# Macaron block: ternary gated feed-forward, selective state-space scan, second feed-forward

A Trainium2 kernel in raw Bass, and a series of changes to it. Each change is traced through the code, then its result is given.

The kernel handles 4096 tokens in 16 chunks of 256, with a software pipeline of phases `fill`, `first`, `loop`, `last` and `drain`. Each phase runs 32 slots, and `SLOTS` says which job PE starts in which slot, so one phase mixes work for the previous, present and next chunk. PE fills rotating PSUM pairs; ScalarE and VectorE drain them a fixed number of slots later, while one state-space step per slot runs through `exps`, `u_times_b`, `scan_of` and `states_T`. The convolution keeps its input in `cin`, its history in `hist` and its sum in `xc`. Order between engines rests on counting semaphores, most of whose targets are computed from the chunk, the half, the step or the job.

## The inputs

The reference program's inputs, by name, type and shape:

~~~text
L0_attn_resid: float32 [4, 1024, 512]
L0_attn_norm_w: float32 [512]
L0_attn_W_skip: float32 [512, 1024]
L0_attn_W_in: float32 [512, 1024]
L0_attn_conv_w: float32 [4, 1, 1024]
L0_attn_conv_b: float32 [1024]
L0_attn_W_delta_1: float32 [1024, 128]
L0_attn_W_delta_2: float32 [128, 1024]
L0_attn_b_delta_2: float32 [1024]
L0_attn_W_B: float32 [1024, 16]
L0_attn_W_C: float32 [1024, 16]
L0_attn_A_log: float32 [1024, 16]
L0_attn_W_D: float32 [1024]
L0_attn_W_out: float32 [1024, 512]
L0_ffn_W_up: float32 [2048, 512]
L0_ffn_W_gate: float32 [2048, 512]
L0_ffn_W_down: float32 [512, 2048]
~~~

## The kernel

This version passes the check below. Parts that the changes do not touch are left out, as marked.

~~~python
import numpy as np
import concourse.bass as bass
from concourse import mybir
from contextlib import ExitStack
P = 128
D, E, F, N, DD = 512, 1024, 2048, 16, 128
B, L = 4, 1024
TAPS = 4
TOK = B * L
CH = 256
TB = CH // P
NCH = TOK // CH
CPB = L // CH
DB, EB, FB = D // P, E // P, F // P
HE = EB // 2
CONV_STEPS = 2 + (TAPS - 1) * HE
STEPS = 2 * N
PAIRS = FB // 2
XSLOTS = 4
EPS = 1e-5
TEPS = 1e-8
XN_SCALE = 1024.0
HID_SCALE = 2.0 ** -24
PARTS = {"OM": EB, "DN1": FB, "DN2": FB, "SK_0": HE, "SK_1": HE, "IN_0": HE, "IN_1": HE}
PLANES = 4
BBS = STEPS // PLANES
SLOTS = [
    ["D2_1", "T1", ("OM", 0, 1)],
    ["YT_1", "BB_1", ("OM", 1, 3)],
    ["UG1_0", ("OM", 3, 4)],
    [("OM", 4, 7)],
    [("OM", 7, 8), "UG1_1"],
    ["BB_2", "UG1_2"],
    ["UG1_3"],
    ["UG1_4"],
    ["UG1_5"],
    ["BB_3", "UG1_6"],
    ["UG1_7"],
    [("DN1", 0, 6)],
    ["T2", ("DN1", 6, 11)],
    ["BB_4", ("DN1", 11, 16)],
    [("SK_0", 0, 3)],
    [("SK_0", 3, 4), ("SK_1", 0, 2)],
    [("SK_1", 2, 4), "Tp"],
    ["BB_5", "UG2_0"],
    ["YT_0", ("IN_0", 0, 3)],
    [("IN_0", 3, 4), "UG2_1"],
    ["UG2_2"],
    ["BB_6", ("IN_1", 0, 2)],
    [("IN_1", 2, 4)],
    ["UG2_3"],
    ["UG2_4"],
    ["BB_7", "UG2_5"],
    ["D1", "BC"],
    ["UG2_6"],
    ["D2_0", "UG2_7"],
    ["BB_0", ("DN2", 0, 5)],
    [("DN2", 5, 11)],
    [("DN2", 11, 16)],
]
SLOTS = [[j if isinstance(j, tuple) else (j, 0, 1) for j in jobs] for jobs in SLOTS]
PREV = {"YT_1", "OM", "T2", "DN2"} | {f"UG2_{p}" for p in range(PAIRS)}
THIS = {"D2_1", "SK_0", "SK_1", "YT_0"} | {f"BB_{q}" for q in range(1, BBS)}
NEXT = {"T1", "DN1", "Tp", "IN_0", "IN_1", "D1", "BC", "D2_0", "BB_0"} | {f"UG1_{p}" for p in range(PAIRS)}
ORDER = []
START_OF, SLOT_OF = {}, {}
PAIR_OF = {}
NPAIR = 3
NEXT_LN = 28
# ... lines 70 to 82 left out
PHASES = {"fill": NEXT, "first": THIS | NEXT, "loop": PREV | THIS | NEXT, "last": PREV | THIS, "drain": PREV}
JOBS = {(ph, p): [n for n in ORDER if n in has and PAIR_OF[n] == p] for ph, has in PHASES.items() for p in range(NPAIR)}
# ... lines 85 to 95 left out
def ffn_run(ph, i, kind):
    if ph == "fill":
        return 0
    if ph == "first":
        return 1
    return 2 * i + (kind - 1) if ph == "loop" else (2 * NCH - 2 if ph == "last" else 2 * NCH - 1)
def ln_run(ph, i, kind):
    if ph in ("fill", "first"):
        return {"fill": 0, "first": 2}[ph] + {"1": 0, "p": 1, "n": 2}[kind]
    if ph == "loop":
        return 3 * i + {"1": 1, "2": 2, "p": 3, "n": 4}[kind]
    return 3 * NCH - 1 + (0 if ph == "last" else 1)
def rstd_run(ph, i, kind):
    if ph in ("fill", "first"):
        return {"fill": 0, "first": 1}[ph] + {"1": 0, "n": 1}[kind]
    if ph == "loop":
        return 2 * i + {"1": 0, "2": 1, "n": 2}[kind]
    return 2 * NCH - 1 + (0 if ph == "last" else 1)
def need(eng, sem, value):
    if isinstance(value, int) and value <= 0:
        return
    eng.wait_ge(sem, value)
def macaron_kernel(nc, resid, norm_w, W_skip, W_in, conv_w, conv_b, W_delta_1, W_delta_2, b_delta_2, W_B, W_C,
                   A_log, W_D, W_out, W_up, W_gate, W_down, out):
    f32, f16, f8, i32 = mybir.dt.float32, mybir.dt.float16, mybir.dt.float8e4, mybir.dt.int32
    ACT = mybir.ActivationFunctionType
    ALU = mybir.AluOpType
    AX = mybir.AxisListType
# ... lines 124 to 126 left out
    with ctx:
        def sb(name, shape, dt=f32, where=ctx):
            return where.enter_context(nc.sbuf_tensor(name, shape, dt))
        def sem(name):
            return ctx.enter_context(nc.semaphore(name))
# ... lines 132 to 140 left out
        NV = DB + TAPS * EB + 3 * EB
# ... lines 142 to 196 left out
        ps = ctx.enter_context(nc.psum_tensor("ps", [P, 8, 512], f32))
# ... lines 198 to 228 left out
        NQ = 6
        QB = 4
        block = ctx.enter_context(nc.Block())
        def phases(eng, run):
            run("fill", -1)
            run("first", 0)
            with eng.Fori(1, NCH - 1) as i:
                run("loop", i)
            run("last", NCH - 1)
            run("drain", NCH)
        def at_slot(names, lag):
            table = {}
            for name in ORDER:
                if name in names:
                    table.setdefault(SLOT_OF[name] + lag, []).append(name)
            return table
        @block.sync
        def _(sp):
            sp.dma_start(vrow[0:DB, :], norm_w.rearrange("(r p) -> r p", p=P)).then_inc(vec_loaded, 16)
            o = DB
            sp.dma_start(vrow[o:o + TAPS * EB, :], conv_w.rearrange("k o (r p) -> (k o r) p", p=P)).then_inc(vec_loaded, 16)
            o += TAPS * EB
            for v in (conv_b, b_delta_2, W_D):
                sp.dma_start(vrow[o:o + EB, :], v.rearrange("(r p) -> r p", p=P)).then_inc(vec_loaded, 16)
                o += EB
            sp.dma_start(wraw[0][:, :].rearrange("p (f d) -> p f d", d=D),
# ... lines 255 to 269 left out
            def load_x(c):
                sp.wait_ge(x_loaded, 16 * c)
                sp.dma_start(xs[:, bass.ds(c % XSLOTS, 1), :, :].rearrange("p s t d -> p (s t) d"),
                             x_dram[bass.ds(c, 1)].rearrange("s p t d -> p (s t) d")).then_inc(x_loaded, 16)
            def store(ph, i):
                pr, before = job_no(ph, i, "DN2")
                sp.wait_ge(pair_used[pr], before + 1)
                sp.sem_inc(sp_go, 1)
                sp.dma_start(out_dram[bass.ds(i - 1, 1)].rearrange("s p t d -> p (s t) d"),
                             xs[:, bass.ds((i - 1) % XSLOTS, 1), :, :].rearrange("p s t d -> p (s t) d")
                             ).then_inc(out_stored, 16)
                sp.wait_ge(out_stored, 16 * i)
                sp.sem_inc(sp_go, 1)
# ... lines 283 to 300 left out
        def _(pool):
            def go():
                pool.sem_inc(pool_go, 1)
# ... lines 304 to 315 left out
            pool.wait_ge(a_exp, 1)
            pl.tensor_scalar(a_neg[:, :, :], a_neg[:, :, :], -1.0, None, ALU.mult).then_inc(a_done, 1)
            pool.wait_ge(vec_step, 2)
            pool.wait_ge(q_saved, NQ * QB)
            pl.memset(abar[:, :, :, 0], 0.0).then_inc(abar_zero, 1)
            pool.wait_ge(dve_const, B + 3)
            def u_times_b(ph, i, s):
                S, half, n = STEPS * i + s, s // N, s % N
                if s % PLANES == 0 and s:
                    pr, before = job_no(ph, i, f"BB_{s // PLANES}")
                    need(pool, pair_used[pr], before + 1)
                if n == 0:
                    need(pool, u_ready, 2 * i + half + 1)
                need(pool, hT_ready, 2 * S - 2)
                if ph != "last" or s < 2:
                    need(pool, carry_saved, S - 1)
                go()
                pl.tensor_copy(h[:, s % 2, :, 0], carry[:, HE * s:HE * (s + 1)])
                pl.tensor_tensor(h[:, s % 2, :, 1:], u[:, half * HE:(half + 1) * HE, :],
                                 bb[:, (s // PLANES) % 2, s % PLANES:s % PLANES + 1, :].broadcast_to([P, HE, CH]),
                                 ALU.mult).then_inc(ub_ready, 1)
            def planes_0(ph, i):
                pr, before = job_no(ph, i, "BB_0")
                need(pool, pair_used[pr], before + 1)
                go()
            def rstd(ph, i, kind):
                r = rstd_run(ph, i, kind)
                need(pool, ln_moments, TB * ln_run(ph, i, kind) + TB)
                pl.tensor_tensor(rt[:, 0, :], mv[:, :, 1], eps_c[:, :], ALU.add).then_inc(rstd_step, 1)
                need(pool, rstd_step, 3 * r + 1)
                pl.tensor_tensor(rt[:, 1, :], rt[:, 0, :], mhalf_c[:, :], ALU.pow).then_inc(rstd_step, 1)
                need(pool, rstd_step, 3 * r + 2)
                pl.tensor_tensor(rt[:, 2, :], rt[:, 1, :], scale_c[:, :], ALU.mult).then_inc(rstd_step, 1)
            def rms(ph, i):
                k = i + 1
                need(pool, ln_moments, TB * ln_run(ph, i, "p") + TB)
                pl.tensor_tensor(rt[:, 0, :], mv[:, :, 1], eps_c[:, :], ALU.add).then_inc(rms_step, 1)
                need(pool, rms_step, 6 * k + 1)
                pl.tensor_tensor(rt[:, 1, :], rt[:, 0, :], mhalf_c[:, :], ALU.pow).then_inc(rms_step, 1)
                need(pool, rms_step, 6 * k + 2)
                pl.tensor_tensor(rt[:, 3, :], rt[:, 1, :], rt[:, 1, :], ALU.mult).then_inc(rms_step, 1)
                need(pool, rms_step, 6 * k + 3)
                pl.tensor_tensor(rt[:, 4, :], rt[:, 3, :], mv[:, :, 1], ALU.mult).then_inc(rms_step, 1)
                need(pool, rms_step, 6 * k + 4)
                pl.tensor_tensor(rt[:, 3, :], rt[:, 4, :], eps_c[:, :], ALU.add).then_inc(rms_step, 1)
                need(pool, rms_step, 6 * k + 5)
                pl.tensor_tensor(rt[:, 5, :], rt[:, 3, :], mhalf_c[:, :], ALU.pow).then_inc(rms_step, 1)
            def x12(ph, i):
                k = i + 1
                need(pool, xn_ready, TB * ln_run(ph, i, "p") + TB)
                go()
                slot = k % XSLOTS
                pl.tensor_tensor(xs[:, slot, :, :], xs[:, slot, :, :], xn[:, :, :], ALU.add).then_inc(x12_ready, 1)
            def hidden_low(ph, i, kind, p):
                g = PAIRS * ffn_run(ph, i, kind) + p
                need(pool, hh_ready, g + 1)
                pl.tensor_tensor(hl[:, 2 * p:2 * p + 2, :], act[:, p % 2, :].rearrange("q (f t) -> q f t", f=2),
                                 hh[:, 2 * p:2 * p + 2, :], ALU.subtract).then_inc(hl_ready, 1)
            def u_of(c, half):
                need(pool, delta_ready, 2 * c + half + 1)
                need(pool, xc_ready, 2 * c + half + 1)
                pl.tensor_tensor(u[:, half * HE:(half + 1) * HE, :], delta[:, half * HE:(half + 1) * HE, :],
                                 xc[:, half * HE:(half + 1) * HE, :], ALU.mult).then_inc(u_ready, 1)
            def x_times_d(i):
                need(pool, z_ready, 2 * i)
                need(pool, xc_ready, 2 * i + 2)
                go()
                pl.tensor_tensor(xw[:, :, :], xc[:, HE:, :], wd[:, HE:].unsqueeze(2).broadcast_to([P, HE, CH]),
                                 ALU.mult).then_inc(xw_ready, 1)
            hl_at = at_slot([f"UG{k}_{p}" for k in (1, 2) for p in range(PAIRS)], 2)
            def run(ph, i):
                has = PHASES[ph]
                scan = "SK_0" in has
                for s in range(STEPS + 2):
                    if scan and s < STEPS:
                        u_times_b(ph, i, s)
                    if s == SLOT_OF["D2_1"] + 2 and scan:
                        u_of(i, 1)
                    if s == SLOT_OF["OM"] + 1 and "OM" in has:
                        rstd(ph, i, "2")
                    for name in hl_at.get(s, ()):
                        if name in has:
                            hidden_low(ph, i, int(name[2]), int(name[4]))
                    if s == SLOT_OF["DN1"] + 1 and "DN1" in has:
                        rms(ph, i)
                    if s == SLOT_OF["DN1"] + 2 and "DN1" in has:
                        x12(ph, i)
                    if s == SLOT_OF["YT_1"] + 3 and scan:
                        x_times_d(i)
                    if s == NEXT_LN and "T1" in has:
                        rstd(ph, i, "n")
                    if s == SLOT_OF["D2_0"] + 2 and "D2_0" in has:
                        u_of(i + 1, 0)
                    if s == SLOT_OF["BB_0"] + 2 and "BB_0" in has:
                        planes_0(ph, i)
            rstd("fill", -1, "1")
            phases(pool, run)
        @block.scalar
        def _(sc):
            ac = nc.scalar
            junk = ps[:, 0:4, :].rearrange("p a b -> p (a b)")
            for m in range(3):
                sc.wait_ge(raw_loaded[m], 16)
                for q in range(4):
                    if 4 * m + q:
                        sc.wait_ge(abs_ready, 4 * m + q)
                    ac.activation(junk, wraw[m][:, q * F:(q + 1) * F], ACT.Abs,
                                  accum_out=asum[:, m, q:q + 1]).then_inc(abs_ready, 1)
            sc.wait_ge(alog_loaded, 16)
            ac.activation(a_neg[:, :, :], a_neg[:, :, :], ACT.Exp).then_inc(a_exp, 1)
            def save_q(hb):
                m, part = hb // 2, hb % 2
                for b in range(QB):
                    sc.wait_ge(qt_ready, QB * hb + b + 1)
                    src = ps[:, 4 + b, :].bitcast(f16)
                    if m < 2:
# ... lines 432 to 437 left out
            for hb in range(NQ):
                save_q(hb)
            sc.wait_ge(vec_step, 2)
            sc.wait_ge(a_done, 1)
            sc.wait_ge(abar_zero, 1)
            sc.wait_ge(q_saved, NQ * QB)
            def exps(ph, i, s):
                S, half, n = STEPS * i + s, s // N, s % N
                if n == 0:
                    need(sc, delta_ready, 2 * i + half + 1)
                need(sc, scanned, S - 1)
                for e in range(HE):
                    k = half * HE + e
                    ins = ac.activation(abar[:, s % 2, e, 1:], delta[:, k, :], ACT.Exp, scale=a_neg[:, k, n:n + 1])
                ins.then_inc(abar_ready, 1)
            def ready(ph, i, name):
                pr, before = job_no(ph, i, name)
                need(sc, pair_ready[pr], before + 1)
                return pr, pair[pr]
            def flat(pp):
                return pp.rearrange("p a b -> p (a b)")
            def x_high(ph, i, kind):
                pr, pp = ready(ph, i, f"T{kind}")
                ac.activation(xh[:, :, :].rearrange("p d t -> p (d t)"), flat(pp), ACT.Copy).then_inc(xh_ready, 1)
            def tanh_up(ph, i, kind, p):
                g = PAIRS * ffn_run(ph, i, kind) + p
                need(sc, hl_ready, g - 1)
                pr, pp = ready(ph, i, f"UG{kind}_{p}")
                ac.activation(act[:, p % 2, :], pp[:, 0, :], ACT.Tanh, scale=tanh_sc[:, 0:1]).then_inc(tanh_ready, 1)
            def hidden_high(ph, i, kind, p):
                pr, before = job_no(ph, i, f"UG{kind}_{p}")
                need(sc, pair_used[pr], before + 1)
                ac.activation(hh[:, 2 * p:2 * p + 2, :], act[:, p % 2, :].rearrange("q (f t) -> q f t", f=2),
                              ACT.Copy).then_inc(hh_ready, 1)
            def x_norm_T(ph, i):
                pr, pp = ready(ph, i, "Tp")
                for d in range(DB):
                    ins = ac.activation(xrT[:, d, :], flat(pp)[:, d * CH:(d + 1) * CH], ACT.Copy, scale=nw[:, d:d + 1])
                ins.then_inc(pair_used[pr], 1)
            def conv_in(ph, i, half):
                need(sc, conv_step, CONV_STEPS * (2 * (i + 1) + half))
                need(sc, x12_ready, i + 2)
                pr, pp = ready(ph, i, f"IN_{half}")
                ac.activation(cin[:, :, TAPS - 1:], flat(pp).rearrange("p (e t) -> p e t", e=HE), ACT.Copy)
                if half == 0:
                    need(sc, z_ready, 2 * i + 1)
                else:
                    need(sc, xw_ready, i + 1)
                for e in range(HE):
                    b = half * HE + e
                    w = cw[:, (TAPS - 1) * EB + b:(TAPS - 1) * EB + b + 1]
                    ins = ac.activation(xc[:, b, :], flat(pp)[:, e * CH:(e + 1) * CH], ACT.Identity, scale=w, bias=cb[:, b:b + 1])
                ins.then_inc(pair_used[pr], 1)
            def conv_tanh(i, half):
                c = i + 1
                need(sc, conv_step, CONV_STEPS * (2 * c + half + 1))
                need(sc, xc_ready, 2 * c + half)
                ac.activation(tmp_h, xc[:, half * HE:(half + 1) * HE, :], ACT.Tanh).then_inc(ctanh_ready, 1)
            def delta_rank(ph, i):
                pr, pp = ready(ph, i, "D1")
                ac.activation(d1[:, :], pp[:, 0, 0:CH], ACT.Copy).then_inc(pair_used[pr], 1)
            def b_and_c(ph, i):
                need(sc, c_copied, i + 1)
                pr, pp = ready(ph, i, "BC")
                ac.activation(bcn[:, :, :], pp[:, 0, 0:TB * 2 * N].rearrange("p (t n) -> p t n", t=TB),
                              ACT.Copy).then_inc(pair_used[pr], 1)
            def softplus(ph, i, half):
                c = i + 1 if half == 0 else i
                g = 4 * (2 * c + half)
                pr, pp = ready(ph, i, f"D2_{half}")
                for e in range(HE):
                    b = half * HE + e
                    ins = ac.activation(delta[:, b, :], flat(pp)[:, e * CH:(e + 1) * CH], ACT.Identity, bias=b2[:, b:b + 1])
                ins.then_inc(pair_used[pr], 1)
                need(sc, pair_used[pr], job_no(ph, i, f"D2_{half}")[1] + 1)
                v = delta[:, half * HE:(half + 1) * HE, :]
                ac.activation(tmp_h, v, ACT.Abs).then_inc(sp_step, 1)
                need(sc, sp_step, 3 * (2 * c + half) + 1)
                ac.activation(tmp_h, tmp_h, ACT.Exp, scale=-1.0).then_inc(sp_step, 1)
                need(sc, sp_step, 3 * (2 * c + half) + 2)
                ac.activation(tmp_h, tmp_h, ACT.Ln, bias=1.0).then_inc(sp_step, 1)
            def planes(ph, i, q):
                c = i + 1 if q == 0 else i
                need(sc, ub_ready, STEPS * c + PLANES * (q - 1))
                pr, pp = ready(ph, i, f"BB_{q}")
                ac.activation(bb[:, q % 2, :, :].rearrange("p n t -> p (n t)"), flat(pp), ACT.Copy).then_inc(pair_used[pr], 1)
            def skip_tanh(ph, i, half):
                pr, pp = ready(ph, i, f"SK_{half}")
                ac.activation(gz[:, half * HE:(half + 1) * HE, :].rearrange("p e t -> p (e t)"), flat(pp), ACT.Tanh,
                              scale=0.5).then_inc(gtanh_ready, 1)
            ug = [f"UG{k}_{p}" for k in (1, 2) for p in range(PAIRS)]
            hh_at = at_slot(ug, 2)
            def run(ph, i):
                has = PHASES[ph]
                scan = "SK_0" in has
                def after(name, lag, s):
                    return name in has and s == SLOT_OF[name] + lag
                if scan:
                    exps(ph, i, 0)
                for s in range(STEPS + 3):
                    if scan and s + 1 < STEPS:
                        exps(ph, i, s + 1)
                    for name in ORDER:
                        if not after(name, 1, s):
                            continue
                        if name[:2] == "UG":
                            tanh_up(ph, i, int(name[2]), int(name[4]))
                        elif name in ("T1", "T2"):
                            x_high(ph, i, int(name[1]))
                        elif name == "Tp":
                            x_norm_T(ph, i)
                        elif name[:2] == "IN":
                            conv_in(ph, i, int(name[3]))
                        elif name == "D1":
                            delta_rank(ph, i)
                        elif name[:2] == "SK":
                            skip_tanh(ph, i, int(name[3]))
                    for name in ORDER:
                        if not after(name, 1, s):
                            continue
                        if name == "BC":
                            b_and_c(ph, i)
                        elif name[:2] == "D2":
                            softplus(ph, i, int(name[3]))
                        elif name[:2] == "BB":
                            planes(ph, i, int(name[3]))
                    for name in hh_at.get(s, ()):
                        if name in has:
                            hidden_high(ph, i, int(name[2]), int(name[4]))
                    for half in range(2):
                        if after(f"IN_{half}", 3, s):
                            conv_tanh(i, half)
            phases(sc, run)
        @block.vector
        def _(ve):
            v = nc.vector
            def go():
                ve.sem_inc(dve_go, 1)
            v.memset(keep[:, :], -1).then_inc(dve_const, 1)
            ve.wait_ge(dve_const, 1)
            for b in range(B):
                v.memset(keep[:, b * CPB:b * CPB + 1], 0).then_inc(dve_const, 1)
# ... lines 580 to 584 left out
            ve.wait_ge(vcol_ready, 1)
            v.tensor_scalar(vcol[:, DB:DB + (TAPS + 1) * EB], vcol[:, DB:DB + (TAPS + 1) * EB], 0.5, None,
                            ALU.mult).then_inc(vec_step, 1)
            for m in range(3):
                ve.wait_ge(abs_ready, 4 * (m + 1))
                v.reduce_sum(asum1[:, m:m + 1], asum[:, m, :], AX.X).then_inc(asum_ready, 1)
                ve.wait_ge(asums_ready, m + 1)
                v.tensor_scalar(wscale[:, m:m + 1], ps[:, 6, m:m + 1], 1.0 / (F * D), TEPS, ALU.mult,
                                ALU.add).then_inc(scale_step, 1)
                ve.wait_ge(scale_step, 3 * m + 1)
                v.tensor_scalar(thr[:, 0, m:m + 1], wscale[:, m:m + 1], 0.5, None, ALU.mult).then_inc(scale_step, 1)
                v.tensor_scalar(thr[:, 1, m:m + 1], wscale[:, m:m + 1], -0.5, None, ALU.mult).then_inc(scale_step, 1)
                ve.wait_ge(scale_step, 3 * m + 3)
                half_len = F * D // P // 2
                for part in range(2):
# ... lines 600 to 602 left out
                    src = wraw[m][:, part * half_len:(part + 1) * half_len]
                    v.tensor_scalar(qh[:, hb % 2, :], src, thr[:, 0, m:m + 1], None, ALU.is_gt).then_inc(gt_ready, 1)
                    ve.wait_ge(gt_ready, hb + 1)
                    v.scalar_tensor_tensor(out=qh[:, hb % 2, :], in0=src, scalar=thr[:, 1, m:m + 1],
                                           in1=qh[:, hb % 2, :], op0=ALU.is_lt, op1=ALU.subtract).then_inc(q_ready, 1)
            v.tensor_scalar(tanh_sc[:, :], wscale[:, 0:1], -0.5 / XN_SCALE, None, ALU.mult).then_inc(vec_step, 1)
            v.tensor_tensor(prod_sc[:, 0:1], wscale[:, 0:1], wscale[:, 1:2], ALU.mult).then_inc(scale_step, 1)
            ve.wait_ge(scale_step, 10)
            v.tensor_tensor(prod_sc[:, 1:2], prod_sc[:, 0:1], wscale[:, 2:3], ALU.mult).then_inc(scale_step, 1)
            ve.wait_ge(scale_step, 11)
            v.tensor_scalar(down_sc[:, :], prod_sc[:, 1:2], -0.5 * 0.5 / (HID_SCALE * XN_SCALE * XN_SCALE), None,
                            ALU.mult).then_inc(scale_step, 1)
            ve.wait_ge(scale_step, 12)
            ve.wait_ge(a_done, 1)
            ve.wait_ge(q_saved, NQ * QB)
            def ready(ph, i, name):
                pr, before = job_no(ph, i, name)
                need(ve, pair_ready[pr], before + 1)
                return pr, pair[pr]
            def flat(pp):
                return pp.rearrange("p a b -> p (a b)")
            def start_chunk(i):
                need(ve, delta_ready, 2 * i + 1)
                for t in range(TB):
                    need(ve, y_added[t], STEPS * i)
                go()
                v.tensor_copy(ccur[:, :, :], bcn[:, :, N:2 * N]).then_inc(c_copied, 1)
            def scan_of(i, s):
                S = STEPS * i + s
                need(ve, abar_ready, S + 1)
                need(ve, ub_ready, S + 1)
                hh_s = h[:, s % 2, :, :].rearrange("p e t -> p (e t)")
                v.tensor_tensor_scan(hh_s, abar[:, s % 2, :, :].rearrange("p e t -> p (e t)"), hh_s, 0.0, ALU.mult,
                                     ALU.add).then_inc(scanned, 1)
            def save_carry(i, s):
                need(ve, scanned, STEPS * i + s + 1)
                nxt = keep[:, i + 1:i + 2] if isinstance(i, int) else keep[:, bass.ds(i + 1, 1)]
                v.tensor_tensor(carry[:, HE * s:HE * (s + 1)].bitcast(i32), h[:, s % 2, :, CH].bitcast(i32),
                                nxt.broadcast_to([P, HE]), ALU.bitwise_and).then_inc(carry_saved, 1)
# ... lines 642 to 655 left out
            def moments(ph, i, kind, slot):
                l = ln_run(ph, i, kind)
                go()
                for t in range(TB):
                    v.bn_stats(st[:, t, :], xs[:, slot, t, :]).then_inc(ln_stats, 1)
                need(ve, ln_stats, TB * l + TB)
                go()
                for t in range(TB):
                    v.bn_aggr(mv[:, t, :], st[:, t, :]).then_inc(ln_moments, 1)
            def normalise(ph, i, kind, slot):
# ... lines 666 to 672 left out
                for t in range(TB):
                    v.tensor_scalar(xn[:, t, :], xs[:, slot, t, :], mv[:, t, 0:1], rt[:, row, t:t + 1], ALU.subtract,
                                    ALU.mult).then_inc(xn_ready, 1)
            def rms_scaled(ph, i):
                need(ve, xn_ready, TB * ln_run(ph, i, "p") + TB)
                for t in range(TB):
                    ins = v.tensor_scalar(xr[:, t, :], xn[:, t, :], rt[:, 5, t:t + 1], None, ALU.mult)
                ins.then_inc(xr_ready, 1)
            def x_low(ph, i, kind):
                need(ve, xh_ready, ffn_run(ph, i, kind) + 1)
                pr, pp = ready(ph, i, f"T{kind}")
                v.tensor_tensor(xl[:, :, :].rearrange("p d t -> p (d t)"), flat(pp), xh[:, :, :].rearrange("p d t -> p (d t)"),
                                ALU.subtract).then_inc(pair_used[pr], 1)
            def hidden(ph, i, kind, p):
                g = PAIRS * ffn_run(ph, i, kind) + p
                need(ve, tanh_ready, g + 1)
                pr, pp = ready(ph, i, f"UG{kind}_{p}")
                a = act[:, p % 2, :]
                v.scalar_tensor_tensor(out=a, in0=a, scalar=1.0, in1=pp[:, 0, :], op0=ALU.add, op1=ALU.mult).then_inc(silu_ready, 1)
                need(ve, silu_ready, g + 1)
                v.scalar_tensor_tensor(out=a, in0=pp[:, 1, :], scalar=HID_SCALE, in1=a, op0=ALU.mult,
                                       op1=ALU.mult).then_inc(pair_used[pr], 1)
            def add_to_stream(ph, i, name, slot, factor):
                pr, pp = ready(ph, i, name)
                for t in range(TB):
                    xx = xs[:, slot, t, :]
                    ins = v.scalar_tensor_tensor(out=xx, in0=pp[:, t, :], scalar=factor, in1=xx, op0=ALU.mult, op1=ALU.add)
                ins.then_inc(pair_used[pr], 1)
                need(ve, pair_used[pr], job_no(ph, i, name)[1] + 1)
            def conv(ph, i, half, part):
                c = i + 1
                g = CONV_STEPS * (2 * c + half)
                pr, before = job_no(ph, i, f"IN_{half}")
                if part == 0:
                    need(ve, conv_step, g)
                    need(ve, x12_ready, c + 1)
                    pt, tb = job_no(ph, i, "Tp")
                    need(ve, pair_ready[pt], tb + 1)
                    v.tensor_tensor(cin[:, :, 0:TAPS - 1].bitcast(i32), hist[:, half, :, :].bitcast(i32),
                                    (keep[:, c:c + 1] if isinstance(c, int) else keep[:, bass.ds(c, 1)])
                                    .unsqueeze(2).broadcast_to([P, HE, TAPS - 1]), ALU.bitwise_and).then_inc(conv_step, 1)
                    need(ve, pair_used[pr], before + 1)
                    need(ve, conv_step, g + 1)
                    v.tensor_copy(hist[:, half, :, :], cin[:, :, CH:CH + TAPS - 1]).then_inc(conv_step, 1)
                g += 2 + part * (TAPS - 1) * HE // 2
                for tap in range(TAPS - 1):
                    for e in range(HE // 2):
                        b = half * HE + part * HE // 2 + e
                        if tap:
                            need(ve, conv_step, g + HE // 2 * (tap - 1) + e + 1)
                        v.scalar_tensor_tensor(out=xc[:, b, :], in0=cin[:, part * HE // 2 + e, tap:tap + CH],
                                               scalar=cw[:, tap * EB + b:tap * EB + b + 1], in1=xc[:, b, :], op0=ALU.mult,
                                               op1=ALU.add).then_inc(conv_step, 1)
            def conv_silu(i, half):
                c = i + 1
                need(ve, ctanh_ready, 2 * c + half + 1)
                xx = xc[:, half * HE:(half + 1) * HE, :]
                v.scalar_tensor_tensor(out=xx, in0=tmp_h, scalar=1.0, in1=xx, op0=ALU.add, op1=ALU.mult).then_inc(xc_ready, 1)
            def softplus(c, half):
                need(ve, sp_step, 3 * (2 * c + half) + 3)
                dd = delta[:, half * HE:(half + 1) * HE, :]
                v.scalar_tensor_tensor(out=dd, in0=dd, scalar=0.0, in1=tmp_h, op0=ALU.max, op1=ALU.add).then_inc(delta_ready, 1)
            def skip_gate(ph, i, half):
                need(ve, gtanh_ready, 2 * i + half + 1)
                pr, pp = ready(ph, i, f"SK_{half}")
                gg = gz[:, half * HE:(half + 1) * HE, :].rearrange("p e t -> p (e t)")
                v.scalar_tensor_tensor(out=gg, in0=gg, scalar=1.0, in1=flat(pp), op0=ALU.add, op1=ALU.mult).then_inc(pair_used[pr], 1)
            def gated(ph, i, half):
                c = i if half == 0 else i - 1
                pr, pp = ready(ph, i, f"YT_{half}")
                hb = slice(half * HE, (half + 1) * HE)
                if half == 0:
                    yx = xc[:, hb, :]
                    for e in range(HE):
                        ins = v.scalar_tensor_tensor(out=yx[:, e, :], in0=yx[:, e, :], scalar=wd[:, e:e + 1],
                                                     in1=flat(pp)[:, e * CH:(e + 1) * CH], op0=ALU.mult, op1=ALU.add)
                else:
                    need(ve, xw_ready, i)
                    yx = xw[:, :, :]
                    ins = v.tensor_tensor(yx.rearrange("p e t -> p (e t)"), flat(pp), yx.rearrange("p e t -> p (e t)"), ALU.add)
                ins.then_inc(pair_used[pr], 1)
                need(ve, pair_used[pr], job_no(ph, i, f"YT_{half}")[1] + 1)
                v.tensor_tensor(gz[:, hb, :], yx, gz[:, hb, :], ALU.mult).then_inc(z_ready, 1)
            def run(ph, i):
                scan = "SK_0" in PHASES[ph]
                if scan:
                    start_chunk(i)
                for s in range(STEPS + 3):
# ... lines 761 to 764 left out
                    background(ph, i, s)
                    if scan and 1 <= s <= STEPS:
                        y_add(i, s - 1)
            def background(ph, i, s):
                has = PHASES[ph]
                nslot = (i + 1) % XSLOTS
                pslot = (i - 1) % XSLOTS
                def after(name, lag):
                    return name in has and s == SLOT_OF[name] + lag
                for name in ORDER:
                    if not after(name, 1):
                        continue
                    if name[:2] == "UG":
                        hidden(ph, i, int(name[2]), int(name[4]))
                    elif name in ("T1", "T2"):
                        x_low(ph, i, int(name[1]))
                    elif name == "OM":
                        add_to_stream(ph, i, "OM", pslot, 0.5)
                        moments(ph, i, "2", pslot)
                    elif name == "DN1":
                        add_to_stream(ph, i, "DN1", nslot, down_sc[:, 0:1])
                        moments(ph, i, "p", nslot)
                    elif name == "DN2":
                        add_to_stream(ph, i, "DN2", pslot, down_sc[:, 0:1])
                    elif name[:2] == "IN":
                        conv(ph, i, int(name[3]), 0)
                    elif name[:2] == "SK":
                        skip_gate(ph, i, int(name[3]))
                    elif name[:2] == "YT":
                        gated(ph, i, int(name[3]))
                for half in range(2):
                    if after(f"IN_{half}", 2):
                        conv(ph, i, half, 1)
                    if after(f"IN_{half}", 3):
                        conv_silu(i, half)
                    if after(f"D2_{half}", 2):
                        softplus(i + 1 if half == 0 else i, half)
                if after("OM", 2):
                    if "Tp" in has:
                        need(ve, x12_ready, i + 1)
                    normalise(ph, i, "2", pslot)
                if after("DN1", 2):
                    if "T2" in has:
                        pr, before = job_no(ph, i, "T2")
                        need(ve, pair_ready[pr], before + 1)
                    normalise(ph, i, "p", nslot)
                    rms_scaled(ph, i)
                if "T1" in has and s == NEXT_LN:
                    need(ve, x_loaded, 16 * (i + 3))
                    moments(ph, i, "n", (i + 2) % XSLOTS)
                if "T1" in has and s == NEXT_LN + 1:
                    need(ve, conv_step, CONV_STEPS * (2 * i + 4))
                    normalise(ph, i, "n", (i + 2) % XSLOTS)
            ve.wait_ge(x_loaded, 16)
# ... lines 819 to 822 left out
        def _(pe):
# ... lines 824 to 852 left out
            def states_T(i, s):
                S = STEPS * i + s
                need(pe, scanned, S + 1)
                for t in range(TB):
                    need(pe, y_added[t], S)
                    for e in range(HE):
                        ins = te.transpose(hT[:, t, e * P:(e + 1) * P], h[:, s % 2, e, 1 + t * P:1 + (t + 1) * P], ident[:, :])
                    ins.then_inc(hT_ready, 1)
            def opened(ph, i, name, lo=0):
                pr, before = job_no(ph, i, name)
                if lo == 0:
                    need(pe, pair_used[pr], before)
                return pr, pair[pr]
            def flat(pp):
                return pp.rearrange("p a b -> p (a b)")
            def used(ph, i, name):
                pr, before = job_no(ph, i, name)
                need(pe, pair_used[pr], before + 1)
            def rows_T(ph, i, name, src):
                pr, pp = opened(ph, i, name)
                for d in range(DB):
                    for t in range(TB):
                        ins = te.transpose(flat(pp)[:, d * CH + t * P:d * CH + (t + 1) * P], src[:, t, d * P:(d + 1) * P],
                                           ident[:, :])
                ins.then_inc(pair_ready[pr], 1)
# ... lines 878 to 903 left out
            def project(ph, i, name, w, lo, hi):
                half = int(name[3])
                pr, pp = opened(ph, i, name, lo)
                for e in range(lo, hi):
                    col = (half * HE + e) * P
                    for d in range(DB):
                        ins = te.matmul(flat(pp)[:, e * CH:(e + 1) * CH], w[:, d, col:col + P], xrT[:, d, :],
                                        start=(d == 0), stop=(d == DB - 1))
                if hi == HE:
                    ins.then_inc(pair_ready[pr], 1)
            def delta_1(ph, i):
                need(pe, xc_ready, 2 * (i + 1) + 2)
                pr, pp = opened(ph, i, "D1")
                for e in range(EB):
                    ins = te.matmul(pp[:, 0, 0:CH], w_d1[:, e, :], xc[:, e, :], start=(e == 0), stop=(e == EB - 1))
                ins.then_inc(pair_ready[pr], 1)
            def b_and_c(ph, i):
                pr, pp = opened(ph, i, "BC")
                for t in range(TB):
                    for e in range(EB):
                        ins = te.matmul(pp[:, 0, t * 2 * N:(t + 1) * 2 * N], xc[:, e, t * P:(t + 1) * P], w_bc[:, e, :],
                                        start=(e == 0), stop=(e == EB - 1))
                ins.then_inc(pair_ready[pr], 1)
            def delta_2(ph, i, half):
                pr, pp = opened(ph, i, f"D2_{half}")
                if half == 0:
                    used(ph, i, "D1")
                for e in range(HE):
                    col = (half * HE + e) * P
                    ins = te.matmul(flat(pp)[:, e * CH:(e + 1) * CH], w_d2[:, col:col + P], d1[:, :], start=True, stop=True)
                ins.then_inc(pair_ready[pr], 1)
            def b_planes(ph, i, q):
                if q == 0:
                    used(ph, i, "BC")
                pr, pp = opened(ph, i, f"BB_{q}")
                for j in range(PLANES):
                    n = (PLANES * q + j) % N
                    for t in range(TB):
                        ins = te.transpose(flat(pp)[:, j * CH + t * P:j * CH + (t + 1) * P],
                                           bcn[:, t, n:n + 1].broadcast_to([P, P]), ident[:, :])
                ins.then_inc(pair_ready[pr], 1)
            def y_T(ph, i, half):
                c = i if half == 0 else i - 1
                for t in range(TB):
                    need(pe, y_added[t], STEPS * c + N * (half + 1))
                pr, pp = opened(ph, i, f"YT_{half}")
                for e in range(HE):
                    col = (half * HE + e) * P
                    for t in range(TB):
                        ins = te.transpose(flat(pp)[:, e * CH + t * P:e * CH + (t + 1) * P], y[:, t, col:col + P], ident[:, :])
                ins.then_inc(pair_ready[pr], 1)
# ... lines 955 to 993 left out
            def run(ph, i):
                has = PHASES[ph]
                scan = "SK_0" in has
                for s in range(STEPS):
                    for name, lo, hi in SLOTS[s]:
                        if name in has:
                            job(ph, i, name, lo, hi)
                    if scan:
                        states_T(i, s)
            phases(pe, run)
_ORDER = ['resid', 'norm_w', 'W_skip', 'W_in', 'conv_w', 'conv_b', 'W_delta_1', 'W_delta_2', 'b_delta_2', 'W_B', 'W_C',
          'A_log', 'W_D', 'W_out']
_INS = [f'L0_attn_{n}' for n in _ORDER] + ['L0_ffn_W_up', 'L0_ffn_W_gate', 'L0_ffn_W_down']
def kernel(**inputs):
# ... lines 1008 to 1013 left out
    for name in _INS:
        a = _np.ascontiguousarray(inputs[name])
        arrays[f"in_{name}_dram"] = a
        args.append(nc.dram_tensor(f"in_{name}_dram", a.shape, _mybir.dt.from_np(a.dtype), kind="ExternalInput").ap())
    o = nc.dram_tensor("out_dram", (B, L, D), _mybir.dt.float32, kind="ExternalOutput").ap()
# ... lines 1019 to 1022 left out
~~~

## The check

Each version is built for the chip and then run in the instruction-level simulator with its race detector on. The run must end, and the outputs must be finite and agree with the reference within bounds. A version can fail by a data race (a PSUM bank conflict among them), a semaphore race, a deadlock, NaN or inf, wrong values, a read of memory that it has not written, or a refusal by the build. The simulator fills memory that was never written with NaN and refuses most reads of bytes that still belong to an earlier tile.

## Change 1, to the kernel above

~~~diff
--- before.py
+++ after.py
@@ -13,7 +13,7 @@
 CPB = L // CH
 DB, EB, FB = D // P, E // P, F // P
 HE = EB // 2
-CONV_STEPS = 2 + (TAPS - 1) * HE
+CONV_STEPS = 2 + TAPS * HE
 STEPS = 2 * N
 PAIRS = FB // 2
 XSLOTS = 4
@@ -389,7 +389,7 @@
                 for s in range(STEPS + 2):
                     if scan and s < STEPS:
                         u_times_b(ph, i, s)
-                    if s == SLOT_OF["D2_1"] + 2 and scan:
+                    if s == SLOT_OF["D2_1"] + 1 and scan:
                         u_of(i, 1)
                     if s == SLOT_OF["OM"] + 1 and "OM" in has:
                         rstd(ph, i, "2")
@@ -478,16 +478,8 @@
                 need(sc, conv_step, CONV_STEPS * (2 * (i + 1) + half))
                 need(sc, x12_ready, i + 2)
                 pr, pp = ready(ph, i, f"IN_{half}")
-                ac.activation(cin[:, :, TAPS - 1:], flat(pp).rearrange("p (e t) -> p e t", e=HE), ACT.Copy)
-                if half == 0:
-                    need(sc, z_ready, 2 * i + 1)
-                else:
-                    need(sc, xw_ready, i + 1)
-                for e in range(HE):
-                    b = half * HE + e
-                    w = cw[:, (TAPS - 1) * EB + b:(TAPS - 1) * EB + b + 1]
-                    ins = ac.activation(xc[:, b, :], flat(pp)[:, e * CH:(e + 1) * CH], ACT.Identity, scale=w, bias=cb[:, b:b + 1])
-                ins.then_inc(pair_used[pr], 1)
+                ac.activation(cin[:, :, TAPS - 1:], flat(pp).rearrange("p (e t) -> p e t", e=HE),
+                              ACT.Copy).then_inc(pair_used[pr], 1)
             def conv_tanh(i, half):
                 c = i + 1
                 need(sc, conv_step, CONV_STEPS * (2 * c + half + 1))
@@ -532,11 +524,9 @@
                 scan = "SK_0" in has
                 def after(name, lag, s):
                     return name in has and s == SLOT_OF[name] + lag
-                if scan:
-                    exps(ph, i, 0)
                 for s in range(STEPS + 3):
-                    if scan and s + 1 < STEPS:
-                        exps(ph, i, s + 1)
+                    if scan and s < STEPS:
+                        exps(ph, i, s)
                     for name in ORDER:
                         if not after(name, 1, s):
                             continue
@@ -550,17 +540,14 @@
                             conv_in(ph, i, int(name[3]))
                         elif name == "D1":
                             delta_rank(ph, i)
-                        elif name[:2] == "SK":
-                            skip_tanh(ph, i, int(name[3]))
-                    for name in ORDER:
-                        if not after(name, 1, s):
-                            continue
-                        if name == "BC":
+                        elif name == "BC":
                             b_and_c(ph, i)
                         elif name[:2] == "D2":
                             softplus(ph, i, int(name[3]))
                         elif name[:2] == "BB":
                             planes(ph, i, int(name[3]))
+                        elif name[:2] == "SK":
+                            skip_tanh(ph, i, int(name[3]))
                     for name in hh_at.get(s, ()):
                         if name in has:
                             hidden_high(ph, i, int(name[2]), int(name[4]))
@@ -713,16 +700,24 @@
                                     .unsqueeze(2).broadcast_to([P, HE, TAPS - 1]), ALU.bitwise_and).then_inc(conv_step, 1)
                     need(ve, pair_used[pr], before + 1)
                     need(ve, conv_step, g + 1)
+                    if half == 0:
+                        need(ve, z_ready, 2 * c - 1)
+                    else:
+                        need(ve, xw_ready, c)
                     v.tensor_copy(hist[:, half, :, :], cin[:, :, CH:CH + TAPS - 1]).then_inc(conv_step, 1)
-                g += 2 + part * (TAPS - 1) * HE // 2
-                for tap in range(TAPS - 1):
+                g += 2 + part * TAPS * HE // 2
+                for tap in range(TAPS):
                     for e in range(HE // 2):
                         b = half * HE + part * HE // 2 + e
-                        if tap:
+                        w = cw[:, tap * EB + b:tap * EB + b + 1]
+                        src = cin[:, part * HE // 2 + e, tap:tap + CH]
+                        if tap == 0:
+                            ins = v.tensor_scalar(xc[:, b, :], src, w, cb[:, b:b + 1], ALU.mult, ALU.add)
+                        else:
                             need(ve, conv_step, g + HE // 2 * (tap - 1) + e + 1)
-                        v.scalar_tensor_tensor(out=xc[:, b, :], in0=cin[:, part * HE // 2 + e, tap:tap + CH],
-                                               scalar=cw[:, tap * EB + b:tap * EB + b + 1], in1=xc[:, b, :], op0=ALU.mult,
-                                               op1=ALU.add).then_inc(conv_step, 1)
+                            ins = v.scalar_tensor_tensor(out=xc[:, b, :], in0=src, scalar=w, in1=xc[:, b, :],
+                                                         op0=ALU.mult, op1=ALU.add)
+                        ins.then_inc(conv_step, 1)
             def conv_silu(i, half):
                 c = i + 1
                 need(ve, ctanh_ready, 2 * c + half + 1)
@@ -788,6 +783,8 @@
                         add_to_stream(ph, i, "DN2", pslot, down_sc[:, 0:1])
                     elif name[:2] == "IN":
                         conv(ph, i, int(name[3]), 0)
+                    elif name[:2] == "D2":
+                        softplus(i + 1 if name == "D2_0" else i, int(name[3]))
                     elif name[:2] == "SK":
                         skip_gate(ph, i, int(name[3]))
                     elif name[:2] == "YT":
@@ -797,8 +794,6 @@
                         conv(ph, i, half, 1)
                     if after(f"IN_{half}", 3):
                         conv_silu(i, half)
-                    if after(f"D2_{half}", 2):
-                        softplus(i + 1 if half == 0 else i, half)
                 if after("OM", 2):
                     if "Tp" in has:
                         need(ve, x12_ready, i + 1)
~~~

The change moves the convolution's last tap from ScalarE's `conv_in` to a fourth VectorE tap in `conv` and the bias to `conv`'s tap 0, resizes `CONV_STEPS`, drops the one-step lead of `exps`, and advances `u_of(i, 1)` and VectorE's `softplus` by one slot. Two things are to be checked: whether `conv` reaches its `z_ready` and `xw_ready` waits after their increments are already issued or independently reachable, and whether every `conv_step` wait matches the new increments.

`z_ready` is raised by `gated` on VectorE, to `2 * i + 1` for the first half of chunk `i`. `YT_0` stands in slot 18, so that call is issued in slot 19; `IN_0` ends in slot 19, so `conv` runs in slot 20 and waits for `2 * c - 1`, the same value. `xw_ready` is raised to `i + 1` by GpSimd's `x_times_d(i)` in slot 4, which waits on `z_ready` and `xc_ready` for values that VectorE raises by slot 2. Half 1 waits for `c`, also `i + 1`. In the fill the targets -1 and 0 are skipped by `need`. Both waits can be met, and tap 0 overwrites `xc` behind its last readers.

Each half makes 2 increments, then `TAPS` times `HE // 2` = 8 in each part: 18, which is `2 + TAPS * HE`. Part 1 starts 8 further on. Each later tap waits for the count of the same block's preceding tap. `conv_in`, `conv_tanh` and `CONV_STEPS * (2 * i + 4)` count whole halves, so each wait names the write it needs. `exps`, `u_of(i, 1)` and VectorE's `softplus` keep their waits, and the work those wait for stands in the same or an earlier slot.

Verdict: it passes the check.

Result: the version passed the check.

## Change 2, on top of change 1

~~~diff
--- before.py
+++ after.py
@@ -478,8 +478,16 @@
                 need(sc, conv_step, CONV_STEPS * (2 * (i + 1) + half))
                 need(sc, x12_ready, i + 2)
                 pr, pp = ready(ph, i, f"IN_{half}")
-                ac.activation(cin[:, :, TAPS - 1:], flat(pp).rearrange("p (e t) -> p e t", e=HE),
-                              ACT.Copy).then_inc(pair_used[pr], 1)
+                ac.activation(cin[:, :, TAPS - 1:], flat(pp).rearrange("p (e t) -> p e t", e=HE), ACT.Copy)
+                if half == 0:
+                    need(sc, z_ready, 2 * i + 1)
+                else:
+                    need(sc, xw_ready, i + 1)
+                for e in range(HE):
+                    b = half * HE + e
+                    w = cw[:, (TAPS - 1) * EB + b:(TAPS - 1) * EB + b + 1]
+                    ins = ac.activation(xc[:, b, :], flat(pp)[:, e * CH:(e + 1) * CH], ACT.Identity, scale=w, bias=cb[:, b:b + 1])
+                ins.then_inc(pair_used[pr], 1)
             def conv_tanh(i, half):
                 c = i + 1
                 need(sc, conv_step, CONV_STEPS * (2 * c + half + 1))
~~~

The change makes `conv_in` on ScalarE again write the last tap and bias into `xc` after filling `cin`, while `conv` on VectorE still computes all four taps. Two things are to be checked: whether `conv` writes tap 0 into `xc` only after ScalarE's writes and without adding to them, and whether the `z_ready` and `xw_ready` waits in `conv_in` are reachable and cover earlier readers of `xc`.

`conv_in` writes the four blocks of one half of `xc` and puts the increment of `pair_used[pr]` on the last `ACT.Identity`. The Trainium skill, on its PSUM page, states that ScalarE's queue is strict FIFO, so the earlier blocks are written before it. `conv` passes `need(ve, pair_used[pr], before + 1)` before any tap. Its tap 0 is `v.tensor_scalar(xc[:, b, :], src, w, cb[:, b:b + 1], ALU.mult, ALU.add)`, whose tensor input is `cin` alone, and the two parts cover all four blocks. ScalarE's values are replaced, not added to, so each tap and the bias count once.

For half 0, `z_ready` at `2 * i + 1` comes from `gated` in VectorE's slot 19. ScalarE waits for it in slot 20, and `gated` needs nothing from that call of `conv_in`. For half 1, `xw_ready` at `i + 1` comes from `x_times_d(i)` in GpSimd's slot 4, long before ScalarE's slot 23. `gated`'s product is the last reader of the first half, and `x_times_d` follows `u_of(i, 1)` as last reader of the second. Both waits are reachable and cover the readers.

Verdict: it passes the check.

Result: the version passed the check.

## Change 3, on top of change 1

~~~diff
--- before.py
+++ after.py
@@ -43,9 +43,9 @@
     [("SK_0", 3, 4), ("SK_1", 0, 2)],
     [("SK_1", 2, 4), "Tp"],
     ["BB_5", "UG2_0"],
-    ["YT_0", ("IN_0", 0, 3)],
+    [("IN_0", 0, 3)],
     [("IN_0", 3, 4), "UG2_1"],
-    ["UG2_2"],
+    ["YT_0", "UG2_2"],
     ["BB_6", ("IN_1", 0, 2)],
     [("IN_1", 2, 4)],
     ["UG2_3"],
~~~

The change moves the job `YT_0` two slots later in `SLOTS`, from the slot where `IN_0` begins to the slot after `IN_0` ends. Two things are to be checked: whether the rotation of PSUM pairs stays consistent for the reordered jobs, and whether VectorE issues the `gated` call that raises `z_ready` to `2 * c - 1` before `conv` waits for that value.

`JOBS` lists the jobs of each pair in the sequence of `ORDER`, and PE, ScalarE and VectorE all take pair and count from `job_no`, so they see the same reordering. `IN_0` is finished in slot 19, before `YT_0` opens a pair in slot 20. `conv_in` fills `cin` and raises `pair_used` without anything from `YT_0`. The pairs do not hold up `conv`.

`z_ready` is raised only by `gated`, on VectorE. `YT_0` now stands in slot 20, so `after("YT_0", 1)` is true in slot 21. `IN_0` ends in slot 19, so `conv` for half 0 runs in slot 20.

In the fill `c` is 0 and the target -1 is skipped. In `first`, `i` is 0, `c` is 1 and the target is 1. No `gated` has run: `fill` holds neither `YT` job, and `first` holds only `YT_0`. VectorE waits in slot 20 for an increment that its own slot 21 would make. The Trainium skill's TensorE page calls VectorE's queue strict FIFO, so `gated` cannot pass the blocked wait. Scans stop, and the other engines park behind them.

Verdict: it deadlocks.

Result: the version deadlocked.

~~~text
DeadlockException: Deadlock detected!
simulate(): machine quiescent with 47 timeline(s) still parked — deadlock:
  core 0 I-105: parked on SemWait { wait: SyncWait { sync_type: semaphore, id: 133, ant_name: Some("pair_used0"), wait_mode: sem_ge_reg, wait_value: None, wait_reg: Some("SP_tmp_102") }, receive_overhead_ns: 0 }
  core 0 I-1522: parked on SemWait { wait: SyncWait { sync_type: semaphore, id: 131, ant_name: Some("pair_ready1"), wait_mode: sem_ge_imm, wait_value: Some(18), wait_reg: None }, receive_overhead_ns: 8 }
  core 0 I-1524: parked on DeviceAcquire { device: Engine { engine: Activation, component: WAIT_STAGE }, role: OTHER, parts: DeviceParts { mask: 65535, mode: 0 } }
[cut]
~~~

## Change 4, to the kernel above

~~~diff
--- before.py
+++ after.py
@@ -478,16 +478,8 @@
                 need(sc, conv_step, CONV_STEPS * (2 * (i + 1) + half))
                 need(sc, x12_ready, i + 2)
                 pr, pp = ready(ph, i, f"IN_{half}")
-                ac.activation(cin[:, :, TAPS - 1:], flat(pp).rearrange("p (e t) -> p e t", e=HE), ACT.Copy)
-                if half == 0:
-                    need(sc, z_ready, 2 * i + 1)
-                else:
-                    need(sc, xw_ready, i + 1)
-                for e in range(HE):
-                    b = half * HE + e
-                    w = cw[:, (TAPS - 1) * EB + b:(TAPS - 1) * EB + b + 1]
-                    ins = ac.activation(xc[:, b, :], flat(pp)[:, e * CH:(e + 1) * CH], ACT.Identity, scale=w, bias=cb[:, b:b + 1])
-                ins.then_inc(pair_used[pr], 1)
+                ac.activation(cin[:, :, TAPS - 1:], flat(pp).rearrange("p (e t) -> p e t", e=HE),
+                              ACT.Copy).then_inc(pair_used[pr], 1)
             def conv_tanh(i, half):
                 c = i + 1
                 need(sc, conv_step, CONV_STEPS * (2 * c + half + 1))
@@ -532,11 +524,9 @@
                 scan = "SK_0" in has
                 def after(name, lag, s):
                     return name in has and s == SLOT_OF[name] + lag
-                if scan:
-                    exps(ph, i, 0)
                 for s in range(STEPS + 3):
-                    if scan and s + 1 < STEPS:
-                        exps(ph, i, s + 1)
+                    if scan and s < STEPS:
+                        exps(ph, i, s)
                     for name in ORDER:
                         if not after(name, 1, s):
                             continue
~~~

The change removes the last tap and bias, with the `z_ready` and `xw_ready` waits, from `conv_in`, which now only fills `cin`, and drops the one-step lead of `exps`. Two things are to be checked: whether each block of `xc` holds this chunk's starting value before `conv` accumulates onto it, and whether writes to `xc` still come after `gated` and `x_times_d` have read the previous chunk.

The deleted loop held the one printed write to `xc` that does not also read it. `conv` still runs taps 0 to 2 as `scalar_tensor_tensor` with `in1=xc[:, b, :]`, and `conv_silu` and `gated` update `xc` in place. In the fill, ScalarE's copy into `cin` now raises `pair_used`, so `conv`'s wait passes. Tap 0 of block 0 then reads bytes that `xc` has never been given. The check refuses that read; on a chip the sum would start from leftovers.

Between chunks the order survives. `gated` is in slot 19 of VectorE's stream and `conv` for half 0 in slot 20, where VectorE waits, before any tap, for `conv_step` at `g + 1`, an increment on an instruction issued after `gated`. `x_times_d(i)` is in GpSimd's slot 4, ahead of `u_times_b` for step 20; scan 20 waits for that step's `ub_ready`, and PE waits for scan 20 before it starts `IN_1`.

The diff holds a second fault: tap 3 and `cb` now enter no sum. That shows only in the outputs, after the unwritten read in the first `conv`.

Verdict: it reads memory that it has not written, or goes out of bounds.

Result: the version read memory that it had not written, or went out of bounds.

~~~text
RuntimeError: Attempt to read data for sbuf tensor xc (id: 49) accessed memory that's potentially conflicting with
  - wraw1 (line 129, 
~~~
